# A change to a kernel

A Trainium2 kernel in raw Bass for eight cores. Each change is traced through the code before it is run; then its result is given, and at the end why.

## The inputs

From the reference program:

~~~python
kernel_name = 'mk_recurrent_d2_jaxref_1024_e987e1'
~~~

The reference program's inputs, by name, type and shape, before any split over the cores:

~~~text
L0_attn_x: float32 [8, 2048, 1024]
L0_attn_W1: float32 [1024, 4096]
L0_attn_b1: float32 [4096]
L0_attn_W2: float32 [1024, 1024]
L0_attn_b2: float32 [1024]
L0_attn_gamma: float32 [1024]
L0_attn_beta: float32 [1024]
L0_ffn_routing_token: float32 [1024]
L0_ffn_gamma_l: float32 [1024]
L0_ffn_w1_l: float32 [512, 1024]
L0_ffn_b1_l: float32 [512]
L0_ffn_w2_l: float32 [1024, 512]
L0_ffn_b2_l: float32 [1024]
L0_ffn_gamma_h: float32 [1024]
L0_ffn_w1_h: float32 [4096, 1024]
L0_ffn_b1_h: float32 [4096]
L0_ffn_w2_h: float32 [1024, 4096]
L0_ffn_b2_h: float32 [1024]
L1_attn_Wq: float32 [1024, 1024]
L1_attn_bq: float32 [1024]
L1_attn_Wk: float32 [1024, 1024]
L1_attn_bk: float32 [1024]
L1_attn_Wv: float32 [1024, 1024]
L1_attn_bv: float32 [1024]
L1_ffn_w1_w: float32 [4096, 1024]
L1_ffn_w1_s: float32 [4096]
L1_ffn_w2_w: float32 [4096, 1024]
L1_ffn_w2_s: float32 [4096]
L1_ffn_h1_w: float32 [4096, 4096]
L1_ffn_h1_s: float32 [4096]
L1_ffn_h2_w: float32 [4096, 4096]
L1_ffn_h2_s: float32 [4096]
L1_ffn_w3_w: float32 [1024, 4096]
L1_ffn_w3_s: float32 [1024]
~~~

## The kernel

This version passes the check below. Parts that the changes do not touch are left out, as marked.

~~~python
import numpy as np
import ml_dtypes
from contextlib import ExitStack
import concourse.bass as bass
import concourse.mybir as mybir
from concourse.bass_utils import run_bass_kernel_spmd
F32 = mybir.dt.float32
BF16 = mybir.dt.bfloat16
I32 = mybir.dt.int32
AF = mybir.ActivationFunctionType
AX = mybir.AxisListType
OP = mybir.AluOpType
T = 2048
D = 1024
NCH = 8
NTT = 16
# ... lines 17 to 24 left out
def build_program():
    nc = bass.Bass("TRN2", target_bir_lowering=False)
    dtn = lambda n, s, d, k: nc.dram_tensor(n, s, d, kind=k).ap()
    xtok = dtn("xtok", [T, D], F32, "ExternalInput")
# ... lines 29 to 49 left out
    xrsp = internal("xrsp", [T, D], BF16)
# ... lines 51 to 56 left out
    sgsp = internal("sgsp", [D, T], BF16).rearrange("(c p) t -> p c t", p=128)
# ... lines 58 to 74 left out
    def big(name, kb, shape, dt):
        return at(name, 7.25 + kb, shape, dt)
    psP = es.enter_context(nc.psum_tensor("psP", [128, 8, 512], F32))
    def pb(b):
        return psP[:, b, :]
    def pbh(b):
        return psP[:, b, :].bitcast(BF16)
    _streams = {}
    def stream(name):
        if name not in _streams:
            _streams[name] = Ctr(nc, es, name)
        return _streams[name]
    ct = Ctr(nc, es, "ct")
    cs = Ctr(nc, es, "cs")
    cv = Ctr(nc, es, "cv")
    cg = Ctr(nc, es, "cg")
    Q = {"t": [], "s": [], "v": [], "g": [], "y": []}
    def dma(q, st, out, in_):
        st.n += 16
        Q[q].append(lambda e, o=out, i=in_, h=st.h: e.dma_start(out=o, in_=i).then_inc(h, 16))
        return (st, st.n)
    def y_dma(st, out, in_):
        return dma("y", st, out, in_)
# ... lines 98 to 102 left out
    def g_dma(st, out, in_):
        return dma("g", st, out, in_)
    def wt(q, ctr, v):
        if v > 0:
            Q[q].append(lambda e, h=ctr.h, vv=v: e.wait_ge(h, vv))
    def tok(ctr):
        return (ctr, ctr.n)
    def wk(q, *toks):
        for t in toks:
            if t is not None:
                wt(q, t[0], t[1])
    def TN(emit): Q["t"].append(emit)
    def SN(emit): Q["s"].append(emit)
    def VN(emit): Q["v"].append(emit)
    def _inc(q, ctr, emit):
        ctr.n += 1
        Q[q].append(lambda e, f=emit: f(e).then_inc(ctr.h, 1))
        return (ctr, ctr.n)
    def TI(emit): return _inc("t", ct, emit)
    def SI(emit): return _inc("s", cs, emit)
    def VI(emit): return _inc("v", cv, emit)
    def GI(emit): return _inc("g", cg, emit)
    VD = lambda: VN(lambda v: v.drain())
    bank_free = [None] * 8
    ring = list(range(8))
    def hold(b):
        wk("t", bank_free[b])
    def take():
# ... lines 131 to 139 stand in the diff
                  ("gl", 8), ("gh", 8), ("b1l", 4), ("b2l", 8), ("b1h", 32),
                  ("bq", 8), ("bk", 8), ("bv", 8), ("w1s", 32), ("w2s", 32),
                  ("h1s", 32), ("h2s", 32), ("w3s", 8)):
        VC[nm] = _o; _o += k
    VR = {}
    _o = 0
    for nm, k in (("b1", 4096), ("b2h", 1024), ("bv", 1024), ("b2", 1024), ("rt", 1024),
                  ("b2l", 1024), ("tb", 2048)):
        VR[nm] = _o; _o += k
    vrs = lambda nm, a, b: VROW[0:1, VR[nm] + a:VR[nm] + b]
    vcol = small("vcol", [128, 288], F32)
    vcs = lambda nm, j: vcol[:, VC[nm] + j:VC[nm] + j + 1]
# ... lines 152 to 154 left out
    eye_bf = small("eye_bf", [128, 128], BF16)
    hind_bf = small("hind_bf", [128, 128], BF16)
    sel2 = small("sel2", [128, 2, 128], F32)
    bns = [small(f"bns{i}", [128, 12], F32) for i in range(2)]
    mv = small("mv", [128, 16, 2], F32)
    ve = small("ve", [128, 16, 2], F32)
    sd = small("sd", [128, 16, 2], F32)
    c16 = {nm: small("c_" + nm, [128, 16], F32) for nm in
# ... lines 163 to 184 left out
    VI(lambda v: v.tensor_copy(eye_bf[:], eye[:]))
# ... lines 186 to 194 left out
    v2 = [big(f"v2{i}", 72 + 8 * i, [128, NTT, 256], BF16) for i in range(2)]
    pt = [big(f"pt{i}", 88 + 4 * i, [128, 2048], BF16) for i in range(3)]
    b1v_bf = big("b1v_bf", 124, [1, D], BF16)
    au = big("au", 126, [128, NCH, NTT, 130], BF16)
    gl = big("gl", 158.5, [128, 4, T], BF16)
    NX = 6
    xt0 = [big(f"xt0{i}", 100 + 4 * i, [128, D], F32) for i in range(NX)]
    rtb = big("rtb", 88, [128, D], F32)
    sjunk = big("sjunk", 92, [128, D], BF16)
    w1lf = [big(f"w1lf{i}", kb, [128, 4, 512], F32) for i, kb in enumerate((80, 60))]
# ... lines 205 to 218 stand in the diff
        if tt < NTT:
            sl = tt % NX
            if x0_free[sl] is not None:
                wk("y", *x0_free[sl])
            x0_ld[tt] = y_dma(qx0[sl], xt0[sl][:], xtok[tt * 128:(tt + 1) * 128, :])
    for tt in range(4):
        load_x0(tt)
    k_rt = y_dma(stream("qrt"), rtb[:], vrs("rt", 0, 1024).partition_broadcast(128))
    w1lv = w1lT.rearrange("(c p) n -> p c n", p=128)
    qw1l = [stream("qw1l0"), stream("qw1l1")]
    ld_w1l = [y_dma(qw1l[0], w1lf[0][:], w1lv[:, 0:4, :])]
    for tt in range(4, NX):
        load_x0(tt)
    ld_w1l.append(y_dma(qw1l[1], w1lf[1][:], w1lv[:, 4:8, :]))
    wk("g", x0_ld[3])
    ld_wu[0] = g_dma(qwu[0], wuqk[0][:], Wuqk[0, :, :, :])
    ld_wv[0] = g_dma(qwv, wv2[:], Wv2[0, :, :, :])
    ld_b1v = g_dma(stream("qb1v"), b1v_bf[:], vrs("b1", 1024, 2048))
    def fold_w1l(hf):
        wk("v", ld_w1l[hf])
        for c in range(4):
            (VN if c < 3 else VI)(lambda v, c=c, hf=hf: v.tensor_scalar(
                w1l[:, 4 * hf + c, :], w1lf[hf][:, c, :], vcs("gl", 4 * hf + c), None, OP.mult))
        return tok(cv)
    bank_of = {}
    def proj_uqk(p, nm, g, half):
# ... lines 245 to 260 left out
        SI(lambda s, dst=dst, g=g, b=b, bj=bj: s.activation(
            dst[:, g * 512:(g + 1) * 512], pb(b), AF.Silu, bias=vcs("b1", bj)))
        give(b, tok(cs))
        proj_done[(p, nm, g)] = tok(cs)
    def proj_v2(p, tp, t2):
# ... lines 266 to 269 left out
        tt = 2 * tp + t2
        for c in range(NCH):
            TN(lambda t, c=c, tt=tt, t2=t2, b=b: t.matmul(
                pb(b)[:, t2 * 256:(t2 + 1) * 256], xn[:, c, tt * 128:(tt + 1) * 128], wv2[:, c, :],
                start=(c == 0), stop=False))
        (TN if t2 == 0 else TI)(lambda t, t2=t2, b=b, p=p: t.matmul(
# ... lines 276 to 280 left out
        SI(lambda s, tp=tp, b=b, p=p: s.activation(
            v2[(p // 2) % 2][:, 2 * tp:2 * tp + 2, :], pb(b).rearrange("p (t n) -> p t n", t=2), AF.Silu))
        give(b, tok(cs))
        proj_done[(p, "v")] = proj_done[(p + 1, "v")] = tok(cs)
    proj_done = {}
# ... lines 286 to 292 stand in the diff
    k_xr = {}
    R, NM, RQ, RR, NR = (c16[n] for n in ("rstd", "nmr", "rq", "rr", "nmrr"))
    def stats(bl):
        B4 = slice(4 * bl, 4 * bl + 4)
        for tt in range(4 * bl, 4 * bl + 4):
            sl = tt % NX
            bs = bns[tt % 2]
            wk("v", x0_ld[tt])
            VD()
            VN(lambda v, sl=sl, bs=bs: v.bn_stats(bs[:, 0:6], xt0[sl][:, 0:512]))
            VN(lambda v, sl=sl, bs=bs: v.bn_stats(bs[:, 6:12], xt0[sl][:, 512:1024]))
            VD()
            VN(lambda v, tt=tt, bs=bs: v.bn_aggr(mv[:, tt, :], bs[:]))
        VD()
        VN(lambda v, B4=B4: v.tensor_scalar(ve[:, B4, 0], mv[:, B4, 1], 1e-5, None, OP.add))
        VI(lambda v, B4=B4: v.tensor_copy(ve[:, B4, 1], mv[:, B4, 1]))
        wk("s", tok(cv))
        SI(lambda s, B4=B4: s.activation(sd[:, B4, :], ve[:, B4, :], AF.Sqrt))
        wk("v", tok(cs))
        VN(lambda v, B4=B4: v.reciprocal(R[:, B4], sd[:, B4, 0]))
        VD()
        VN(lambda v, B4=B4: v.scalar_tensor_tensor(NM[:, B4], mv[:, B4, 0], -1.0, R[:, B4], OP.mult, OP.mult))
        VN(lambda v, B4=B4: v.tensor_tensor(RQ[:, B4], sd[:, B4, 1], R[:, B4], OP.mult))
        VD()
        VN(lambda v, B4=B4: v.tensor_scalar(RQ[:, B4], RQ[:, B4], 1e-12 / 32.0, None, OP.max))
        VD()
        VN(lambda v, B4=B4: v.reciprocal(RQ[:, B4], RQ[:, B4]))
        VD()
        VN(lambda v, B4=B4: v.tensor_tensor(RR[:, B4], R[:, B4], RQ[:, B4], OP.mult))
        k_st[bl] = VI(lambda v, B4=B4: v.tensor_tensor(NR[:, B4], NM[:, B4], RQ[:, B4], OP.mult))
# ... lines 323 to 328 stand in the diff
            k_n = SI(lambda s, tt=tt, sl=sl, s2=s2: s.activation(
                xnb[s2][:], xt0[sl][:], AF.Identity, bias=c16["nmr"][:, tt:tt + 1],
                scale=c16["rstd"][:, tt:tt + 1]))
        else:
            wk("g", xnb_free[s2])
# ... lines 334 to 350 stand in the diff
            (TN if c < NCH - 1 else TI)(lambda t, c=c, b=b, s2=s2: t.transpose(
                pbh(b)[:, c * 128:(c + 1) * 128], xnb[s2][:, c * 128:(c + 1) * 128], eye_bf[:]))
        xnb_free[s2] = tok(ct)
        wk("v", tok(ct))
        VI(lambda v, tt=tt, b=b: v.tensor_copy(
            xn[:, :, tt * 128:(tt + 1) * 128], pbh(b).rearrange("p (c n) -> p c n", c=NCH)))
        give(b, tok(cv))
        k_xn[tt // 4] = tok(cv)
# ... lines 359 to 367 stand in the diff
        give(b, tok(cs))
        k_xr[tt // 4] = tok(cs)
        wk("v", k_rt)
        VD()
        k_s = VI(lambda v, tt=tt, sl=sl: v.scalar_tensor_tensor(
            sjunk[:], xt0[sl][:], mv[:, tt, 0:1], rtb[:], OP.subtract, OP.mult,
            accum_out=c16["sraw"][:, tt:tt + 1]))
        x0_free[sl] = (k_n, k_r, k_s)
        load_x0(tt + NX)
    def light1(bl, m):
        b = take()
        for c in range(NCH):
            (TN if c < NCH - 1 else TI)(lambda t, c=c, b=b, m=m: t.matmul(
# ... lines 381 to 383 left out
        SI(lambda s, m=m, b=b, bl=bl: s.activation(
            gl[:, m, bl * 512:(bl + 1) * 512], pb(b), AF.Gelu, bias=vcs("b1l", m)))
        give(b, tok(cs))
    stats(0)
    rows = {}
    for tt in range(2):
        rows[tt] = scale_rows(tt)
    for tt in range(4):
# ... lines 392 to 427 left out
    k_phaseA = (tok(ct), tok(cs), tok(cv), tok(cg))
# ... lines 429 to 433 left out
        TI(lambda t, b=b: t.transpose(pb(b)[0:16, 0:128], col, eye[:]))
        wk("v", tok(ct))
        VI(lambda v, b=b: v.tensor_copy(srt[:], pb(b)[0:16, 0:128]))
# ... lines 437 to 439 left out
    def routing():
# ... lines 441 to 474 left out
        for tt in range(NTT):
# ... lines 476 to 490 left out
        row_ops = [
# ... lines 492 to 494 left out
            lambda v: v.tensor_scalar(cell(3), cell(2), -1.0, float(NHEAVY), OP.mult, OP.add),
            lambda v: v.tensor_scalar(erow[:], srow[:], cell(2), None, OP.is_equal),
            lambda v: v.tensor_tensor_scan(jrow[:], erow[:], erow[:], 0.0, OP.add, OP.max),
            lambda v: v.tensor_scalar(jrow[:], jrow[:], cell(3), None, OP.is_le),
            lambda v: v.tensor_tensor(erow[:], erow[:], jrow[:], OP.mult),
            lambda v: v.tensor_scalar(jrow[:], srow[:], cell(2), None, OP.is_lt),
            lambda v: v.tensor_tensor(erow[:], erow[:], jrow[:], OP.add),
            lambda v: v.tensor_tensor_scan(jrow[:], erow[:], erow[:], 0.0, OP.add, OP.max),
            lambda v: v.tensor_tensor(row4[:], row4[:], jrow[:], OP.subtract),
            lambda v: v.scalar_tensor_tensor(jrow[:], jrow[:], -1.0, row4[:], OP.add, OP.subtract),
            lambda v: v.tensor_tensor(jrow[:], jrow[:], erow[:], OP.mult),
            lambda v: v.tensor_tensor(jrow[:], jrow[:], row4[:], OP.add)]
        for i, f in enumerate(row_ops):
            yield (0.3 if i == 3 else 4.5 if i in (5, 10) else 2.5), 0
            VD()
            VN(f)
        yield 2.5, 0
        VD()
        k = VI(lambda v: v.tensor_copy(srow[:].bitcast(I32), jrow[:]))
        wk("y", k)
        k = y_dma(stream("qr8"), dest_d, srow[:].bitcast(I32))
        wk("y", k)
# ... lines 517 to 523 stand in the diff
        qtab = stream("qtab")
        for tt in range(NTT):
            qtab.n += 16
            Q["g"].append(lambda g, tt=tt: g.indirect_dma_start(
                tab_d, bass.IndirectOffsetOnAxis(desti[:, tt:tt + 1], 0), tokid[:, tt:tt + 1], None
                ).then_inc(qtab.h, 16))
# ... lines 530 to 541 stand in the diff
            Q["g"].append(lambda g, st=st: g.indirect_dma_start(
# ... lines 543 to 549 stand in the diff
        yield 0, 16
        for c in range(NCH):
            for hf in range(2):
# ... lines 553 to 558 stand in the diff
    def cast_dram(nm, a, b):
        g_dma(qcast[nm], bdst[nm][a:b, :, :], bsrc[nm][a:b, :, :])
    cast_list = []
    for nm in ("w1", "w2"):
        cast_list += [(nm, i, i + 4) for i in range(0, 32, 4)]
    cast_list += [("h1", i, i + 1) for i in range(32)]
    def cast_next():
        if cast_list:
            wk("g", tok(ct))
            cast_dram(*cast_list.pop(0))
# ... lines 569 to 572 left out
    W2c = big("W2c", 174.5, [128, NCH, D], BF16)
    w2l = big("w2l", 190.5, [128, 4, D], BF16)
# ... lines 575 to 583 left out
        sl = j % 2
        wk("y", k, w2s_free[sl])
        w2_ld[j] = y_dma(qw2[sl], w2s[sl][:], W2d[(j % 8) * 128:(j % 8 + 1) * 128, :])
    def w2_sum(j):
        sl = j % 2
        wk("v", w2_ld[j])
        VD()
        if j == 0:
            VN(lambda v, sl=sl: v.tensor_scalar(accW[:], w2s[sl][:], vcs("gm", 0), None, OP.mult))
            VI(lambda v, sl=sl: v.tensor_scalar(accB[:], w2s[sl][:], vcs("bt", 0), None, OP.mult))
        else:
            VN(lambda v, sl=sl, j=j: v.scalar_tensor_tensor(
                accW[:], w2s[sl][:], vcs("gm", j), accW[:], OP.mult, OP.add))
            VI(lambda v, sl=sl, j=j: v.scalar_tensor_tensor(
                accB[:], w2s[sl][:], vcs("bt", j), accB[:], OP.mult, OP.add))
        w2s_free[sl] = tok(cv)
        w2_load(None)
# ... lines 601 to 603 left out
        TI(lambda t, b=b, f=f: t.matmul(pb(b), ones_f[:], accW[:, f * 512:(f + 1) * 512], start=True, stop=True))
        wk("v", tok(ct))
        VI(lambda v, b=b, f=f: v.tensor_scalar(accW[:, f * 512:(f + 1) * 512], pb(b), 1.0 / D, None, OP.mult))
        give(b, tok(cv))
    k_accW = [None]
# ... lines 609 to 611 left out
        sl = j % 2
# ... lines 613 to 615 left out
        VI(lambda v, sl=sl, c=c: v.scalar_tensor_tensor(
            W2c[:, c, :], w2s[sl][:], vcs("gm", c), accW[:], OP.mult, OP.subtract))
# ... lines 618 to 628 left out
        VI(lambda v, c=c, b=b, hf=hf: v.tensor_scalar(
            xrhT[:, c, hf * 512:(hf + 1) * 512], pbh(b)[:, 0:512], vcs("gh", c), None, OP.mult))
# ... lines 631 to 639 left out
        sl = n % 8
        wk("g", w1h_free[sl])
        w1h_ld[n] = g_dma(qw1h[sl], w1hs[sl][:], w1ht[n, :, :])
    def fills(p):
        out = []
        if p < 7:
# ... lines 646 to 654 left out
            if n % 2 == 0:
# ... lines 656 to 658 left out
                if n + 2 < 8:
                    out.append((0, lambda: load_wv(n + 2)))
            for g in range(NTG):
                for h in range(2):
                    out.append((1, lambda g=g, h=h: proj_uqk(n, "u", g, h)))
        else:
            def begin():
                wk("g", tok(ct), tok(cs), tok(cv))
                for n in range(4):
                    load_w1h(n)
            out.append((1, lambda: None))
            out.append((1, begin))
        return out
    wu_free = {}
    def load_wu(p):
        wk("g", tok(ct))
        ld_wu[p] = g_dma(qwu[p % 2], wuqk[p % 2][:], Wuqk[p, :, :, :])
    def load_wv(p):
        wk("g", tok(ct))
        ld_wv[p // 2] = g_dma(qwv, wv2[:], Wv2[p // 2, :, :, :])
    for b in range(8):
        wk("t", bank_free[b])
    ring[:] = [7]
    bank_free[7] = None
# ... lines 683 to 689 stand in the diff
    def av_unit(u):
        ents, sl, ex = u
        wk("t", ex)
        for i, (p, g, tk) in enumerate(ents):
            if tk == 0:
                wk("t", av_free[0])
            for h in range(2):
                (TI if h == 1 else TN)(lambda t, p=p, tk=tk, sl=sl, i=i, h=h: t.matmul(
# ... lines 698 to 700 left out
                    start=(tk == 0), stop=(tk == NTT - 1), tile_position=(0, 64 * h), skip_group_check=True))
            if tk == NTT - 1:
                wk("v", tok(ct), proj_done[(p, "u", g)])
                VI(lambda v, p=p, g=g: v.scalar_tensor_tensor(
                    au[:, p, 4 * g:4 * g + 4, 0:128], psP[:, 6, :].rearrange("p (t n) -> p t n", t=4), 1.0 / 2048.0,
                    u_p[p % 2][:, g * 512:(g + 1) * 512].rearrange("p (t n) -> p t n", t=4), OP.mult, OP.mult))
# ... lines 707 to 710 left out
        sl = un[0] % 3
# ... lines 712 to 726 left out
        SI(lambda s, sl=sl, n=n, base=base: s.activation(
            pt[sl][:, 0:n * 1024], psP[:, base:base + 2 * n, :], AF.Silu))
# ... lines 729 to 745 left out
    for ui, (which, ents) in enumerate(units):
# ... lines 747 to 756 left out
        while k < len(fl) and done <= tot * (step - 1) / 40.0:
# ... lines 758 to 762 left out
        for d in range(7):
            if 0 <= ui + d - 1 < len(closes) and closes[ui + d - 1]:
                room = UNIT * (d + 1)
                break
        while job is not None:
# ... lines 768 to 772 left out
            elif len(job) > 2 and (not ring or backlog + job[0] > 1.6):
                break
            elif backlog + job[0] > room + 0.6:
                break
            else:
                backlog += job[0]
# ... lines 779 to 791 stand in the diff
    w2hs = [big(f"w2hs{i}", kb, [128, 8, 512], BF16) for i, kb in enumerate((64, 80, 72))]
    c2b = big("c2b", 88, [128, D], F32)
    gjunk = big("gjunk", 92, [128, 128], F32)
# ... lines 795 to 800 stand in the diff
    w2h_ld = {}
    k_B = (tok(ct), tok(cs), tok(cv))
    for q in ("t", "s", "v", "y", "g"):
# ... lines 804 to 806 left out
    k1 = y_dma(stream("qb2h"), b2hl[:], vrs("b2h", 0, 1024).partition_broadcast(128))
    k2 = y_dma(stream("qb2l"), hidt[:], vrs("b2l", 0, 1024).partition_broadcast(128))
    k3 = y_dma(stream("qb2"), c2b[:], vrs("b2", 0, 1024).partition_broadcast(128))
    k_hl = y_dma(stream("qhl"), hrow[NHEAVY:NHEAVY + 1, :], vrs("b2l", 0, 1024))
    def load_w2h(n):
        if n >= 8:
            return
        f, j = n // 4, n % 4
        sl = n % 3
        wk("g", w2h_free[sl])
        w2h_ld[n] = g_dma(qw2h[sl], w2hs[sl][:],
                          w2hr[8 * j:8 * j + 8, :, f * 512:(f + 1) * 512].rearrange("k p n -> p k n"))
    ring[:] = list(range(8))
    for b in range(8):
        bank_free[b] = None
# ... lines 822 to 829 left out
        VN(lambda v, tt=tt, b=b: v.scalar_tensor_tensor(
            gjunk[:], pb(b)[:, 0:128], 1.0 / D, eye[:], OP.mult, OP.mult,
            accum_out=c16["ssq"][:, tt:tt + 1]))
        VI(lambda v, tt=tt, b=b: v.tensor_scalar(
            c16["mu"][:, tt:tt + 1], pb(b)[:, 128:129], 1.0 / D, None, OP.mult))
# ... lines 835 to 837 left out
    for ht in range(32):
        sl = ht % 8
        wk("t", w1h_ld[ht])
        for hf in range(2):
# ... lines 842 to 847 left out
            if ht == 30 and hf == 0:
                wk("s", k_b2)
            gh_ready[ht] = SI(lambda s, ht=ht, b=b, hf=hf: s.activation(
                gh[:, ht, hf * 512:(hf + 1) * 512], pb(b), AF.Gelu, bias=vcs("b1h", ht)))
            give(b, tok(cs))
        w1h_free[sl] = tok(ct)
        load_w1h(ht + 8)
        if ht % 2 == 1:
            gram(ht // 2)
        if ht in (2, 4):
            f = ht // 2 - 1
            b = take()
            TI(lambda t, b=b, f=f: t.matmul(pb(b), ones_f[:], accB[:, f * 512:(f + 1) * 512],
                                            start=True, stop=True))
            wk("v", tok(ct), k3)
            VI(lambda v, b=b, f=f: v.tensor_tensor(
                c2b[:, f * 512:(f + 1) * 512], c2b[:, f * 512:(f + 1) * 512], pb(b), OP.add))
            give(b, tok(cv))
        if ht == 6:
            wk("v", k1, k2)
            k_b2 = VI(lambda v: v.tensor_tensor(b2hl[:], b2hl[:], hidt[:], OP.add))
# ... lines 869 to 876 stand in the diff
    VD()
    VN(lambda v: v.tensor_tensor(c16["ra1"][:], c16["mu"][:], c16["mu"][:], OP.mult))
    VD()
    VN(lambda v: v.tensor_tensor(c16["ssq"][:], c16["ssq"][:], c16["ra1"][:], OP.subtract))
    VD()
    k = VI(lambda v: v.tensor_scalar(c16["ssq"][:], c16["ssq"][:], 1e-5, None, OP.add))
    wk("s", k)
    k = SI(lambda s: s.activation(c16["ra1"][:], c16["ssq"][:], AF.Sqrt))
    wk("v", k)
    k_rsa = VI(lambda v: v.reciprocal(c16["rsa"][:], c16["ra1"][:]))
    for q in ("v", "y"):
        wk(q, tok(ct))
    st_h = [None] * 8
    for f in range(2):
        for j in range(4):
# ... lines 892 to 896 left out
            for st in range(8):
                if j == 0:
                    hold(st)
                for kk in range(8):
                    ht = 8 * j + kk
                    (TI if kk == 7 else TN)(lambda t, st=st, ht=ht, kk=kk, sl=sl: t.matmul(
                        pb(st), gh[:, ht, st * 128:(st + 1) * 128], w2hs[sl][:, kk, :],
                        start=(ht == 0), stop=(ht == 31)))
                if j == 3:
                    wk("v", tok(ct), st_h[st])
                    VD()
                    VI(lambda v, st=st, f=f: v.tensor_tensor(
                        hst[st][:], pb(st), b2hl[:, f * 512:(f + 1) * 512], OP.add))
                    bank_free[st] = tok(cv)
                    wk("y", tok(cv))
# ... lines 912 to 1041 stand in the diff
    xn = xn1
    hA = big("hA", 32, [128, 32, QT2], BF16)
    hB = big("hB", 64, [128, 32, QT2], BF16)
    wsl = [big(f"wsl{i}", 96 + 8 * i, [128, 32, 128], BF16) for i in range(NW)]
# ... lines 1046 to 1055 left out
    v_p2 = [sba(f"v_p2{i}", [128, NTT, 128], BF16) for i in range(3)]
# ... lines 1057 to 1102 left out
        VN(lambda v, w=w, p=p: v.tensor_reduce(
            scq[w][:, p:p + 1], raw[:], axis=AX.X, op=OP.max, apply_absolute_value=True))
        VD()
        VN(lambda v, w=w, p=p: v.tensor_scalar(scq[w][:, p:p + 1], scq[w][:, p:p + 1],
                                               1.0 / 127.0, 1e-8, OP.mult, OP.max))
        VD()
        VN(lambda v, w=w, p=p: v.reciprocal(nrm[:, 15:16], scq[w][:, p:p + 1]))
# ... lines 1110 to 1119 left out
        pb = pbh(b)
# ... lines 1121 to 1127 left out
        VI(lambda v, w=w, o=o, pb=pb: v.tensor_copy(
            wT[w][:, :, o:o + 128], pb.rearrange("p (c n) -> p c n", c=NCH)))
# ... lines 1130 to 1142 left out
        VI(lambda v, w=w, dst=dst, g=g, p=p, b=b, bnm=bnm: v.tensor_scalar(
            dst[:, g * 512:(g + 1) * 512], pb(b), scq[w][:, p:p + 1], vcs(bnm, p),
            OP.mult, OP.add))
# ... lines 1146 to 1169 left out
        sl = j % 2
# ... lines 1171 to 1173 left out
        VI(lambda v, src=src, sl=sl, Gs=Gs: v.tensor_tensor(qsq[sl][:], src[:, Gs], src[:, Gs], OP.mult))
        nsq[j] = tok(cv)
    def norm_mm(p, j):
        sl = j % 2
        b = take()
        wk("t", nsq[j])
        TI(lambda t, sl=sl, b=b: t.matmul(pb(b), hind_bf[:], qsq[sl][:], start=True, stop=True))
        qsq_free[sl] = tok(ct)
        wk("v", tok(ct))
        VI(lambda v, j=j, b=b: v.reduce_max(nrm[:, j:j + 1], pb(b), axis=AX.X))
# ... lines 1184 to 1205 left out
        VI(lambda v, p=p, b=b: v.tensor_scalar(nbias[p % 2][:], pb(b)[:, 0:2], -0.125, None, OP.mult))
# ... lines 1207 to 1214 left out
            def f():
                rdy[(w, pp)] = quant_turn(w, pp)
# ... lines 1217 to 1277 left out
        VI(lambda v, b=b: v.reciprocal(rcb[:], pb(b)))
        give(b, tok(cv))
        VD()
        sl = fin_n[0] % 2
        fin_n[0] += 1
        wk("v", st_ctx[sl])
        VI(lambda v, p=p, sl=sl: v.scalar_tensor_tensor(
            cst2[sl][:], cxf[:], scq["v"][:, p:p + 1], rcb[:], OP.mult, OP.mult))
# ... lines 1286 to 1288 left out
    def attn(p, g, grp):
        n = grp_n[0]
        grp_n[0] += 1
        sl = n % 3
# ... lines 1293 to 1315 left out
        for h in range(2):
            emitter = SN if h == 0 else SI
            emitter(lambda s, p=p, sl=sl, h=h: s.activation(
                pt2[sl][:, h * 1024:(h + 1) * 1024], psP[:, 2 * h:2 * h + 2, :], AF.Exp,
                bias=nbias[p % 2][:, h:h + 1], scale=0.125))
# ... lines 1321 to 1392 left out
        sl = j % CB
# ... lines 1394 to 1401 left out
    def combo(gsrc=None, gtok=None):
# ... lines 1403 to 1405 left out
        sl = j % CB
# ... lines 1407 to 1412 left out
        VN(lambda v, oc=oc, sl=sl, g=g: v.scalar_tensor_tensor(
            cmb["r"][sl][:], cmb["c"][sl][:], vcs("bv", oc), g, OP.add, OP.mult))
        VD()
        VN(lambda v, sl=sl: v.tensor_tensor(cmb["x"][sl][:], cmb["x"][sl][:], cmb["s"][sl][:], OP.add))
        VD()
        VI(lambda v, sl=sl: v.tensor_tensor(cmb["r"][sl][:], cmb["r"][sl][:], cmb["x"][sl][:], OP.add))
        cmb["free"][sl] = tok(cv)
        wk("y", tok(cv))
        y_dma(cmb["st"][sl], yv[:, oc, Qs], cmb["r"][sl][:])
# ... lines 1422 to 1427 left out
    def wide_queue(Qi, nm, j):
        return "y" if Qi == 0 and nm == "h1" and j < NW else "g"
    def load_wide(i, Qi, nm, j):
        q = wide_queue(Qi, nm, j)
        if nm in kept and Qi == 0:
            g_dma(wstreams["g"][i][0], wsl[i][:], bsrc[nm][j, :, :])
            wk("y", tok(wstreams["g"][i][0]))
            ld = tok(wstreams["g"][i][0])
            return ld, y_dma(qkeep[i], bdst[nm][j, :, :], wsl[i][:].rearrange("p k n -> p (k n)"))
        if j == 0:
            for st in (qkeep if nm in kept else [qcast[nm]]):
# ... lines 1439 to 1445 stand in the diff
        t1_free = [None, None]
        for Qi in range(NQ2):
            Qs = slice(Qi * QT2, (Qi + 1) * QT2)
            for tt in range(4 * Qi, 4 * Qi + 4):
                wk("t", xn1_ready.get(tt))
            for h2 in range(16):
# ... lines 1452 to 1454 left out
                for hh in range(2):
                    ht = 2 * h2 + hh
                    dma(q, wstreams[q][i][hh], wsl[i][:, hh * 16:hh * 16 + 8, :], bdst["w1"][ht, :, :])
                    dma(q, wstreams[q][i][hh], wsl[i][:, hh * 16 + 8:hh * 16 + 16, :], bdst["w2"][ht, :, :])
                    ld.append(tok(wstreams[q][i][hh]))
                for hh in range(2):
                    ht = 2 * h2 + hh
                    wk("t", ld[hh])
                    bks = []
                    for m in range(2):
                        b = take()
                        bks.append(b)
                        for c in range(NCH):
                            emitter = TN if c < NCH - 1 else TI
# ... lines 1469 to 1513 left out
            for oc in range(NCH):
# ... lines 1515 to 1518 left out
                for it in range(32):
                    if oc == 0:
                        wk("t", hA_r[it])
                    emitter = TN if it < 31 else TI
# ... lines 1523 to 1525 left out
                    if it % 4 == 3 and it < 31:
                        yield 4, "o", oc
# ... lines 1528 to 1534 left out
                SI(lambda s, oc=oc, sl=sl, b=b: s.activation(
                    gst[sl][:], pb(b), AF.Silu, scale=vcs("w3s", oc)))
                give(b, tok(cs))
                if Qi < NQ2 - 1:
                    wk("y", tok(cs))
                    y_dma(qg[sl], gsp[:, oc, Qs], gst[sl][:])
                    st_g[sl] = tok(qg[sl])
                else:
                    combo(gst[sl][:], tok(cs))
# ... lines 1544 to 1558 stand in the diff
    FIRST_TOTAL = sum(x[0] for x in first)
    SECOND_TOTAL = sum(x[0] for x in second)
    FIRST_SPAN = 490.0
    SECOND_SPAN = 380.0
    SIDE_TOTAL = sum(sum(x[0] for x in prep(p)) for p in range(1, 8)) + 258 * 6
    SIDE_SPAN = 7936.0 - SECOND_SPAN
    sg = side()
# ... lines 1566 to 1572 stand in the diff
        if stage == "in":
            while f_i < len(first) and f_done + first[f_i][0] / 2 <= FIRST_TOTAL * mdone / FIRST_SPAN:
                first[f_i][1]()
                f_done += first[f_i][0]
# ... lines 1577 to 1582 stand in the diff
            s_i += 1
        closing = (stage == "h" and tile == 31) or (stage == "o" and tile == 7)
        while (nxt is not None and not closing and s_i == len(second)
               and sdone + nxt[0] / 2 <= SIDE_TOTAL * (hdone - SECOND_SPAN) / SIDE_SPAN):
            if sdone == 0:
                for b in range(5):
                    hold(b)
            nxt[1]()
            sdone += nxt[0]
            nxt = next(sg, None)
        if nxt is None and not finished:
            combo_alloc()
            for _ in range(CB - 1):
# ... lines 1596 to 1599 left out
            combo()
    assert cmb["i"] == 32
    for i in range(CB):
        wk("y", tok(cmb["st"][i]))
# ... lines 1604 to 1610 stand in the diff
        wk("y", tok(st))
    blk = es.enter_context(nc.Block())
    def runner(key):
# ... lines 1614 to 1653 left out
    for nm, k in (("L0_attn_b1", 32), ("L0_attn_b2", 8), ("L0_attn_gamma", 8), ("L0_attn_beta", 8),
                  ("L0_ffn_routing_token", 8), ("L0_ffn_gamma_l", 8), ("L0_ffn_gamma_h", 8),
                  ("L0_ffn_b1_l", 4), ("L0_ffn_b2_l", 8), ("L0_ffn_b1_h", 32),
                  ("L1_attn_bq", 8), ("L1_attn_bk", 8), ("L1_attn_bv", 8), ("L1_ffn_w1_s", 32),
                  ("L1_ffn_w2_s", 32), ("L1_ffn_h1_s", 32), ("L1_ffn_h2_s", 32), ("L1_ffn_w3_s", 8)):
# ... lines 1659 to 1687 left out
~~~

## The check

Each version is built for the chip and then run in the instruction-level simulator with its race detector on. The run must end, and the outputs must be finite and agree with the reference within bounds. A version can fail by a data race, a semaphore race, a deadlock, NaN or inf, wrong values, a read of memory that it has not written, or a refusal by the build. The simulator fills memory that was never written with NaN and refuses most reads of bytes that still belong to an earlier tile.

## Change 1, to the kernel above

~~~diff
--- before.py
+++ after.py
@@ -131,9 +131,11 @@
         b = ring.pop(0)
         hold(b)
         return b
+    retired = set()
     def give(b, t):
         bank_free[b] = t
-        ring.append(b)
+        if b not in retired:
+            ring.append(b)
     VC = {}
     _o = 0
     for nm, k in (("b1", 32), ("b2", 8), ("gm", 8), ("bt", 8), ("rt", 8),
@@ -205,14 +207,14 @@
     xrT = big("xrT", 174.5, [128, NCH, 512], BF16)
     w1l = big("w1l", 182.5, [128, NCH, 512], BF16)
     xnb = [big(f"xnb{i}", 190.5 + 2 * i, [128, D], BF16) for i in range(2)]
-    xrb = [big(f"xrb{i}", 194.5 + 2 * i, [128, D], BF16) for i in range(2)]
+    xrb = [big(f"xrb{i}", kb, [128, D], BF16) for i, kb in enumerate((194.5, 196.5, 94, 96))]
     qwu = [stream("qwu0"), stream("qwu1")]
     qwv = stream("qwv")
     ld_wu = {}
     ld_wv = {}
     GI(lambda g: g.iota(tokid[:], [[128, 16]], base=0, channel_multiplier=1))
     qx0 = [stream(f"qx0{i}") for i in range(NX)]
-    qxr = [stream("qxr0"), stream("qxr1")]
+    qxr = [stream(f"qxr{i}") for i in range(4)]
     x0_free = [None] * NX
     x0_ld = {}
     def load_x0(tt):
@@ -286,7 +288,7 @@
     au_done = {}
     VN(lambda v: v.memset(au[:, :, :, 128:130], 1.0))
     xnb_free = [None, None]
-    xrb_free = [None, None]
+    xrb_free = [None] * 4
     xrT_free = [None]
     k_st = {}
     k_xn = {}
@@ -323,6 +325,7 @@
     def scale_rows(tt):
         sl = tt % NX
         s2 = tt % 2
+        s4 = tt % 4
         wk("g", k_st[tt // 4], x0_ld[tt])
         if tt < 4:
             wk("s", k_st[0], x0_ld[tt], xnb_free[s2])
@@ -334,17 +337,18 @@
             k_n = GI(lambda g, tt=tt, sl=sl, s2=s2: g.tensor_scalar(
                 xnb[s2][:], xt0[sl][:], c16["rstd"][:, tt:tt + 1], c16["nmr"][:, tt:tt + 1],
                 OP.mult, OP.add))
-        if xrb_free[s2] is not None:
-            wk("g", *xrb_free[s2])
-        k_r = GI(lambda g, tt=tt, sl=sl, s2=s2: g.tensor_scalar(
-            xrb[s2][:], xt0[sl][:], c16["rr"][:, tt:tt + 1], c16["nmrr"][:, tt:tt + 1],
+        if xrb_free[s4] is not None:
+            wk("g", *xrb_free[s4])
+        k_r = GI(lambda g, tt=tt, sl=sl, s4=s4: g.tensor_scalar(
+            xrb[s4][:], xt0[sl][:], c16["rr"][:, tt:tt + 1], c16["nmrr"][:, tt:tt + 1],
             OP.mult, OP.add))
         wk("y", k_r)
-        st = y_dma(qxr[s2], xrsp[tt * 128:(tt + 1) * 128, :], xrb[s2][:])
+        st = y_dma(qxr[s4], xrsp[tt * 128:(tt + 1) * 128, :], xrb[s4][:])
         return k_n, k_r, st
     def turn_rows(tt, k_n, k_r, st):
         sl = tt % NX
         s2 = tt % 2
+        s4 = tt % 4
         b = take()
         wk("t", k_n)
         for c in range(NCH):
@@ -359,9 +363,9 @@
         b = take()
         wk("t", k_r)
         for c in range(NCH):
-            (TN if c < NCH - 1 else TI)(lambda t, c=c, b=b, s2=s2: t.transpose(
-                pbh(b)[:, c * 128:(c + 1) * 128], xrb[s2][:, c * 128:(c + 1) * 128], eye_bf[:]))
-        xrb_free[s2] = (tok(ct), st)
+            (TN if c < NCH - 1 else TI)(lambda t, c=c, b=b, s4=s4: t.transpose(
+                pbh(b)[:, c * 128:(c + 1) * 128], xrb[s4][:, c * 128:(c + 1) * 128], eye_bf[:]))
+        xrb_free[s4] = (tok(ct), st)
         wk("s", tok(ct), xrT_free[0])
         SI(lambda s, tt=tt, b=b: s.copy(
             xrT[:, :, (tt % 4) * 128:(tt % 4 + 1) * 128], pbh(b).rearrange("p (c n) -> p c n", c=NCH)))
@@ -517,7 +521,11 @@
         k = y_words(stream("qr9"), desti[:], dest_d.rearrange("o (t p) -> p (o t)", p=128))
         w2_load(tok(cv))
         w2_load(None)
-        yield 0, 18
+        for j in range(8):
+            yield 0, 3
+            yield 2.8, 0
+            w2_sum(j)
+        k_accW[0] = tok(cv)
         wk("v", k)
         VI(lambda v: v.tensor_scalar(hdi[:], desti[:], NHEAVY, None, OP.min))
         wk("g", k)
@@ -530,12 +538,9 @@
         k_rows = tok(cv)
         wk("y", tok(qtab))
         k = y_words(stream("qr10"), sidx[:], tab_d[0:NHEAVY, :].rearrange("(t p) o -> p (t o)", p=128))
-        for j in range(8):
-            yield 2.8, 0
-            w2_sum(j)
-        k_accW[0] = tok(cv)
+        yield 0, 16
         wk("g", k, k_rows)
-        wk("g", (qxr[0], qxr[0].n), (qxr[1], qxr[1].n))
+        wk("g", *[tok(st) for st in qxr])
         qxg = stream("qxg")
         for st in range(8):
             qxg.n += 16
@@ -543,7 +548,6 @@
                 xrg[st][:], None, xrsp, bass.IndirectOffsetOnAxis(sidx[:, st:st + 1], 0)
                 ).then_inc(qxg.h, 16))
         k_gather[0] = tok(qxg)
-        yield 0, 8
         for f in range(2):
             yield 0.7, 0, 1
             w2_mean(f)
@@ -553,6 +557,7 @@
                 yield 0.8, 0, 1
                 heavy_turn(c, hf)
         for j in range(8, 16):
+            yield 0, 3
             yield 1.5, 0
             w2_centre(j)
     qcast = {nm: stream("qcast_" + nm) for nm in bsrc}
@@ -683,7 +688,7 @@
     SETS = (0, 4)
     set_free = [None, None]
     pt_free = [None] * 3
-    wk("s", *k_phaseA)
+    wk("s", *k_phaseA, *[tok(st) for st in qxr])
     av_free = [None]
     pend = []
     un = [0]
@@ -779,13 +784,15 @@
             job = next(rg, None)
             if job is None:
                 print("side jobs end at unit", ui, "of", len(units))
-        if ui % 8 == 4 and len(cast_list) > 8:
+        if ui % 7 == 4:
             cast_next()
     while job is not None:
         job = next(rg, None)
     while k < len(fl):
         fl[k][1]()
         k += 1
+    while cast_list:
+        cast_next()
     while pend:
         av_unit(pend.pop(0))
     gh = big("gh", 0, [128, 32, NHEAVY], BF16)
@@ -795,6 +802,17 @@
     b2hl = big("b2hl", 96, [128, D], F32)
     hidt = big("hidt", 60, [128, D], F32)
     hst = [big(f"hst{i}", 100 + 2 * i, [128, 512], F32) for i in range(8)]
+    tail_hg = [big(f"hg{i}", kb, [128, D], F32) for i, kb in enumerate((64, 68, 40, 44))]
+    tail_xt = [big(f"xt{i}", kb, [128, D], F32) for i, kb in enumerate((72, 76, 32, 36))]
+    qxt = [stream(f"qxt{i}") for i in range(4)]
+    xt_ld = {}
+    xt_free = [None] * 4
+    def xt_load(tt):
+        if tt >= NTT:
+            return
+        sl = tt if tt < 4 else tt % 2
+        wk("g", xt_free[sl])
+        xt_ld[tt] = g_dma(qxt[sl], tail_xt[sl][:], xtok[tt * 128:(tt + 1) * 128, :])
     qw2h = [stream(f"qw2h{i}") for i in range(3)]
     qhst = [stream(f"qhst{i}") for i in range(8)]
     w2h_free = [None] * 3
@@ -869,8 +887,8 @@
         if ht == 8:
             wk("g", tok(ct), tok(cv))
             g_dma(stream("qw2l"), w2l[:], w2lT.rearrange("(c p) n -> p c n", p=128))
-        if ht in (14, 20):
-            load_w2h((14, 20).index(ht))
+        if ht in (10, 15):
+            load_w2h((10, 15).index(ht))
         if ht == 28:
             w2h_free[2] = tok(ct)
             load_w2h(2)
@@ -912,130 +930,189 @@
                     st_h[st] = y_dma(qhst[st], hrow[st * 128:(st + 1) * 128, f * 512:(f + 1) * 512], hst[st][:])
             w2h_free[sl] = tok(ct)
             load_w2h(n + 3)
-            if j == 1:
-                for _ in range(4):
-                    cast_next()
+            if f == 1 and j == 1:
+                wk("g", tok(ct))
+                for tt in range(2):
+                    xt_load(tt)
+    hg, xt = tail_hg, tail_xt
+    sv = [big(f"sv{i}", kb, [128, D], F32) for i, kb in enumerate((80, 52))]
+    lg = [big(f"lg{i}", kb, [128, D], F32) for i, kb in enumerate((84, 48))]
+    sgb = [big(f"sgb{i}", kb, [128, D], BF16) for i, kb in enumerate((92, 56))]
+    xn1b = [big(f"xn1b{i}", kb, [128, D], BF16) for i, kb in enumerate((94, 58))]
+    sgt = [big(f"sgt{i}", kb, [128, NCH, 128], BF16) for i, kb in enumerate((124, 60))]
     xn1 = big("xn1", 0, [128, NCH, T], BF16)
-    hg = [big(f"hg{i}", 64 + 4 * i, [128, D], F32) for i in range(2)]
-    xt = [big(f"xt{i}", 72 + 4 * i, [128, D], F32) for i in range(2)]
-    sv = big("sv", 80, [128, D], F32)
-    lg = big("lg", 84, [128, D], F32)
-    sgb = big("sgb", 92, [128, D], BF16)
-    xn1b = big("xn1b", 94, [128, D], BF16)
-    sgt = big("sgt", 124, [128, NCH, 128], BF16)
-    qhg = [stream("qhg0"), stream("qhg1")]
-    qxt = [stream("qxt0"), stream("qxt1")]
-    qsg = stream("qsg")
+    qhg = [stream(f"qhg{i}") for i in range(4)]
+    qsg = [stream(f"qsg{i}") for i in range(2)]
     k_C = (tok(ct), tok(cs), tok(cv))
-    wk("y", *k_C)
     wk("g", *k_C)
     wk("g", k_hl, *st_h)
     hg_ld = {}
-    xt_ld = {}
-    hg_free = [None, None]
-    xt_free = [None, None]
-    st_sg = [None]
-    turned = [None]
+    hg_free = [None] * 4
+    st_sg = [None, None]
     xn1_ready = {}
-    def tail_load(tt):
+    tl = {}
+    two = lambda tt: tt % 2 if tt < 4 else 0
+    four = lambda tt: tt if tt < 4 else tt % 2
+    def hg_load(tt):
         if tt >= NTT:
             return
-        sl = tt % 2
+        sl = four(tt)
         wk("g", hg_free[sl])
         qhg[sl].n += 16
         Q["g"].append(lambda g, tt=tt, sl=sl: g.indirect_dma_start(
             hg[sl][:], None, hrow, bass.IndirectOffsetOnAxis(hdi[:, tt:tt + 1], 0)).then_inc(qhg[sl].h, 16))
         hg_ld[tt] = tok(qhg[sl])
-        wk("g", xt_free[sl])
-        xt_ld[tt] = g_dma(qxt[sl], xt[sl][:], xtok[tt * 128:(tt + 1) * 128, :])
-    def tail_turn(tt, k_x, k_sg):
+    def t_light(tt, bks):
+        tl[tt] = {"b": bks}
+        for f in range(2):
+            hold(bks[2 + f])
+            for c in range(4):
+                (TN if c < 3 else TI)(lambda t, c=c, f=f, tt=tt, b=bks[2 + f]: t.matmul(
+                    pb(b), gl[:, c, tt * 128:(tt + 1) * 128], w2l[:, c, f * 512:(f + 1) * 512],
+                    start=(c == 0), stop=(c == 3)))
+        tl[tt]["l"] = tok(ct)
+    def t_proj(tt):
+        for f in range(2):
+            b = tl[tt]["b"][f]
+            hold(b)
+            for c in range(NCH):
+                (TN if c < NCH - 1 else TI)(lambda t, c=c, f=f, tt=tt, b=b: t.matmul(
+                    pb(b), au[:, c, tt, 0:128], W2c[:, c, f * 512:(f + 1) * 512],
+                    start=(c == 0), stop=(c == NCH - 1)))
+        tl[tt]["w"] = tok(ct)
+    def t_gate(tt):
+        i, sl, bks = two(tt), four(tt), tl[tt]["b"]
+        wk("v", tl[tt]["l"], hg_ld[tt])
+        VD()
+        for f in range(2):
+            (VN if f == 0 else VI)(lambda v, f=f, sl=sl, i=i, b=bks[2 + f]: v.tensor_tensor(
+                lg[i][:, f * 512:(f + 1) * 512], pb(b), hg[sl][:, f * 512:(f + 1) * 512], OP.add))
+        bank_free[bks[2]] = bank_free[bks[3]] = hg_free[sl] = tok(cv)
+        wk("s", tok(cv))
+        tl[tt]["g"] = SI(lambda s, i=i: s.activation(lg[i][:], lg[i][:], AF.Silu))
+        if tt >= 2:
+            hg_load(tt + 2)
+    def t_scale(tt):
+        i, bks = two(tt), tl[tt]["b"]
+        wk("v", tl[tt]["w"])
+        VD()
+        for f in range(2):
+            (VN if f == 0 else VI)(lambda v, f=f, tt=tt, i=i, b=bks[f]: v.scalar_tensor_tensor(
+                sv[i][:, f * 512:(f + 1) * 512], pb(b), c16["rsa"][:, tt:tt + 1],
+                c2b[:, f * 512:(f + 1) * 512], OP.mult, OP.add))
+        bank_free[bks[0]] = bank_free[bks[1]] = tok(cv)
+    def t_join(tt):
+        i = two(tt)
+        wk("v", tl[tt]["g"], sg_turned.get(i))
+        VD()
+        tl[tt]["sg"] = VI(lambda v, i=i: v.tensor_tensor(sgb[i][:], sv[i][:], lg[i][:], OP.mult))
+    def t_stats(tt):
+        i, sl = two(tt), four(tt)
+        wk("v", xt_ld[tt])
+        VD()
+        VN(lambda v, sl=sl, i=i: v.tensor_tensor(xt[sl][:], xt[sl][:], sgb[i][:], OP.add))
+        VD()
+        bs = bns[tt % 2]
+        VN(lambda v, sl=sl, bs=bs: v.bn_stats(bs[:, 0:6], xt[sl][:, 0:512]))
+        VN(lambda v, sl=sl, bs=bs: v.bn_stats(bs[:, 6:12], xt[sl][:, 512:1024]))
+        VD()
+        VN(lambda v, tt=tt, bs=bs: v.bn_aggr(mv[:, tt, :], bs[:]))
+        VD()
+        tl[tt]["sd"] = VI(lambda v, tt=tt: v.tensor_scalar(
+            c16["sd1"][:, tt:tt + 1], mv[:, tt, 1:2], 1e-5, None, OP.add))
+    def t_root(tt, n):
+        wk("s", tl[tt]["sd"])
+        k = SI(lambda s, a=tt - n + 1, e=tt + 1: s.activation(c16["ra1"][:, a:e], c16["sd1"][:, a:e], AF.Sqrt))
+        for t in range(tt - n + 1, tt + 1):
+            tl[t]["ro"] = k
+    def t_bias(tt, n):
+        wk("v", tl[tt]["ro"])
+        VN(lambda v, a=tt - n + 1, e=tt + 1: v.reciprocal(c16["rr"][:, a:e], c16["ra1"][:, a:e]))
+        VD()
+        k = VI(lambda v, a=tt - n + 1, e=tt + 1: v.scalar_tensor_tensor(
+            c16["nm1"][:, a:e], mv[:, a:e, 0], -1.0, c16["rr"][:, a:e], OP.mult, OP.mult))
+        for t in range(tt - n + 1, tt + 1):
+            tl[t]["nm"] = k
+    def t_norm(tt):
+        i, sl = two(tt), four(tt)
+        wk("s", tl[tt]["nm"], x_turned.get(i))
+        tl[tt]["x"] = xt_free[sl] = SI(lambda s, tt=tt, sl=sl, i=i: s.activation(
+            xn1b[i][:], xt[sl][:], AF.Identity, bias=c16["nm1"][:, tt:tt + 1], scale=c16["rr"][:, tt:tt + 1]))
+        if tt >= 2:
+            xt_load(tt + 2)
+    x_turned = {}
+    sg_turned = {}
+    def t_turn_x(tt):
+        i = two(tt)
         b = take()
-        wk("t", k_x)
+        wk("t", tl[tt]["x"])
         for c in range(NCH):
-            (TN if c < NCH - 1 else TI)(lambda t, c=c, b=b: t.transpose(
-                pbh(b)[:, c * 128:(c + 1) * 128], xn1b[:, c * 128:(c + 1) * 128], eye_bf[:]))
+            (TN if c < NCH - 1 else TI)(lambda t, c=c, b=b, i=i: t.transpose(
+                pbh(b)[:, c * 128:(c + 1) * 128], xn1b[i][:, c * 128:(c + 1) * 128], eye_bf[:]))
+        x_turned[i] = tok(ct)
         wk("v", tok(ct))
         VI(lambda v, tt=tt, b=b: v.tensor_copy(
             xn1[:, :, tt * 128:(tt + 1) * 128], pbh(b).rearrange("p (c n) -> p c n", c=NCH)))
         give(b, tok(cv))
         xn1_ready[tt] = tok(cv)
+    def t_turn_sg(tt):
+        i = two(tt)
         b = take()
-        wk("t", k_sg)
+        wk("t", tl[tt]["sg"])
         for c in range(NCH):
-            (TN if c < NCH - 1 else TI)(lambda t, c=c, b=b: t.transpose(
-                pbh(b)[:, c * 128:(c + 1) * 128], sgb[:, c * 128:(c + 1) * 128], eye_bf[:]))
-        turned[0] = tok(ct)
-        wk("s", tok(ct), st_sg[0])
-        SI(lambda s, b=b: s.copy(sgt[:], pbh(b).rearrange("p (c n) -> p c n", c=NCH)))
+            (TN if c < NCH - 1 else TI)(lambda t, c=c, b=b, i=i: t.transpose(
+                pbh(b)[:, c * 128:(c + 1) * 128], sgb[i][:, c * 128:(c + 1) * 128], eye_bf[:]))
+        sg_turned[i] = tok(ct)
+        wk("s", tok(ct), st_sg[i])
+        SI(lambda s, b=b, i=i: s.copy(sgt[i][:], pbh(b).rearrange("p (c n) -> p c n", c=NCH)))
         give(b, tok(cs))
         wk("g", tok(cs))
-        st_sg[0] = g_dma(qsg, sgsp[:, :, tt * 128:(tt + 1) * 128], sgt[:])
-    due = []
-    def tail(tt):
-        sl = tt % 2
-        for b in range(4):
-            hold(b)
-        for f in range(2):
-            for c in range(4):
-                (TN if c < 3 else TI)(lambda t, c=c, f=f, tt=tt: t.matmul(
-                    pb(2 + f), gl[:, c, tt * 128:(tt + 1) * 128], w2l[:, c, f * 512:(f + 1) * 512],
-                    start=(c == 0), stop=(c == 3)))
-        k_l = tok(ct)
-        for f in range(2):
-            for c in range(NCH):
-                (TN if c < NCH - 1 else TI)(lambda t, c=c, f=f, tt=tt: t.matmul(
-                    pb(f), au[:, c, tt, 0:128], W2c[:, c, f * 512:(f + 1) * 512],
-                    start=(c == 0), stop=(c == NCH - 1)))
-        k_w = tok(ct)
-        if due:
-            tail_turn(*due.pop())
-        wk("v", k_l, hg_ld[tt])
-        VD()
-        for f in range(2):
-            (VN if f == 0 else VI)(lambda v, f=f, sl=sl: v.tensor_tensor(
-                lg[:, f * 512:(f + 1) * 512], pb(2 + f), hg[sl][:, f * 512:(f + 1) * 512], OP.add))
-        bank_free[2] = bank_free[3] = hg_free[sl] = tok(cv)
-        wk("s", tok(cv))
-        k_g = SI(lambda s: s.activation(lg[:], lg[:], AF.Silu))
-        wk("v", k_w)
-        for f in range(2):
-            (VN if f == 0 else VI)(lambda v, f=f, tt=tt: v.scalar_tensor_tensor(
-                sv[:, f * 512:(f + 1) * 512], pb(f), c16["rsa"][:, tt:tt + 1],
-                c2b[:, f * 512:(f + 1) * 512], OP.mult, OP.add))
-        bank_free[0] = bank_free[1] = tok(cv)
-        wk("v", k_g, turned[0])
-        VD()
-        k_sg = VI(lambda v: v.tensor_tensor(sgb[:], sv[:], lg[:], OP.mult))
-        wk("v", xt_ld[tt])
-        VD()
-        VN(lambda v, sl=sl: v.tensor_tensor(xt[sl][:], xt[sl][:], sgb[:], OP.add))
-        VD()
-        bs = bns[0]
-        VN(lambda v, sl=sl: v.bn_stats(bs[:, 0:6], xt[sl][:, 0:512]))
-        VN(lambda v, sl=sl: v.bn_stats(bs[:, 6:12], xt[sl][:, 512:1024]))
-        VD()
-        VN(lambda v, tt=tt: v.bn_aggr(mv[:, tt, :], bs[:]))
-        VD()
-        k = VI(lambda v, tt=tt: v.tensor_scalar(c16["sd1"][:, tt:tt + 1], mv[:, tt, 1:2], 1e-5, None, OP.add))
-        wk("s", k)
-        k = SI(lambda s, tt=tt: s.activation(c16["ra1"][:, tt:tt + 1], c16["sd1"][:, tt:tt + 1], AF.Sqrt))
-        wk("v", k)
-        VN(lambda v, tt=tt: v.reciprocal(c16["rr"][:, tt:tt + 1], c16["ra1"][:, tt:tt + 1]))
-        VD()
-        k = VI(lambda v, tt=tt: v.scalar_tensor_tensor(
-            c16["nm1"][:, tt:tt + 1], mv[:, tt, 0:1], -1.0, c16["rr"][:, tt:tt + 1], OP.mult, OP.mult))
-        wk("s", k, turned[0])
-        k_x = SI(lambda s, tt=tt, sl=sl: s.activation(
-            xn1b[:], xt[sl][:], AF.Identity, bias=c16["nm1"][:, tt:tt + 1], scale=c16["rr"][:, tt:tt + 1]))
-        xt_free[sl] = k_x
-        tail_load(tt + 2)
-        due.append((tt, k_x, k_sg))
-    ring[:] = [5, 6, 7]
-    tail_load(0)
-    tail_load(1)
+        st_sg[i] = g_dma(qsg[i], sgsp[:, :, tt * 128:(tt + 1) * 128], sgt[i][:])
+    for tt in (0, 1):
+        hg_load(tt)
+    for tt in (2, 3):
+        hg_load(tt)
+    for tt in (2, 3):
+        xt_load(tt)
     wk("t", k_rsa, tok(stream("qw2l")), k_W2c[0])
-    for tt in range(5):
-        tail(tt)
+    QUAD = ((0, 1, 2, 3), (4, 5, 6, 7))
+    ring[:] = []
+    def turn_with(f, tt, b):
+        ring.append(b)
+        f(tt)
+        ring.remove(b)
+    for tt in (0, 1):
+        t_light(tt, QUAD[tt])
+        t_proj(tt)
+    for tt in (0, 1):
+        t_gate(tt)
+        t_scale(tt)
+    for tt in (2, 3):
+        t_light(tt, QUAD[tt - 2])
+        t_proj(tt)
+    for tt in (0, 1):
+        t_join(tt)
+        t_stats(tt)
+    t_root(1, 2)
+    for tt in (2, 3):
+        t_gate(tt)
+        t_scale(tt)
+    t_bias(1, 2)
+    for tt in (0, 1):
+        t_norm(tt)
+        turn_with(t_turn_sg, tt, 2 + 4 * tt)
+    for tt in (2, 3):
+        t_join(tt)
+        t_stats(tt)
+    t_root(3, 2)
+    for tt in (0, 1):
+        turn_with(t_turn_x, tt, 3 + 4 * tt)
+    t_bias(3, 2)
+    for tt in (2, 3):
+        t_norm(tt)
+        turn_with(t_turn_sg, tt, 0 + 4 * (tt - 2))
+    for tt in (2, 3):
+        turn_with(t_turn_x, tt, 1 + 4 * (tt - 2))
     QT2 = 512
     NQ2 = T // QT2
     NW = 3
@@ -1439,7 +1516,7 @@
                 wk("g", tok(st))
                 wk(q, tok(st))
         return dma(q, wstreams[q][i][0], wsl[i][:], bdst[nm][j, :, :]), None
-    wk("y", *k_C, *st_h, tok(qcast["w1"]), tok(qcast["w2"]))
+    wk("y", *k_C, *st_h, tok(qcast["w1"]), tok(qcast["w2"]), hg_ld[3])
     def main():
         hA_r = [None] * 32
         hB_r = [None] * 32
@@ -1544,15 +1621,29 @@
                     gcomb[sl] = tok(cv)
                 yield 4, "o", oc
     gcomb = [None, None]
-    first = []
-    for tt in range(5, NTT):
-        first.append((10, lambda tt=tt: tail(tt)))
-    first.append((3, lambda: tail_turn(*due.pop())))
+    first = [(1, lambda: wk("v", tok(ct), tok(cs), *st_sg))]
+    for tt in range(4, NTT + 1):
+        steps = []
+        if tt < NTT:
+            steps.append((8, lambda tt=tt: t_light(tt, (0, 1, 2, 3))))
+        if tt > 4:
+            steps.append((4, lambda tt=tt: t_turn_x(tt - 1)))
+        if tt < NTT:
+            steps.append((16, lambda tt=tt: t_proj(tt)))
+        if tt > 4:
+            steps.append((4, lambda tt=tt: t_turn_sg(tt - 1)))
+        if tt < NTT:
+            for f in (t_gate, t_scale, t_join, t_stats):
+                steps.append((4, lambda f=f, tt=tt: f(tt)))
+            steps.append((4, lambda tt=tt: t_root(tt, 1)))
+            steps.append((4, lambda tt=tt: t_bias(tt, 1)))
+            steps.append((4, lambda tt=tt: t_norm(tt)))
+        first += steps
     def open_attention():
         k = (tok(ct), tok(cs), tok(cv))
-        wk("y", *k, st_sg[0])
+        wk("y", *k, *st_sg)
         wk("v", *k)
-        wk("s", *k, *st_h, st_sg[0], *[xt_ld[t] for t in (14, 15)])
+        wk("s", *k, *st_h, *st_sg, *[xt_ld[t] for t in (14, 15)])
         wk("t", *[xn1_ready[t] for t in range(4, NTT)])
         issue_raw(0)
     second = [(0, open_attention)] + prep(0)
@@ -1566,7 +1657,7 @@
     nxt = next(sg)
     f_i = f_done = s_i = s_done = mdone = hdone = sdone = 0
     finished = False
-    ring[:] = [5, 6, 7]
+    ring[:] = [4, 5, 6, 7]
     wk("s", *st_h)
     for step, stage, tile in main():
         mdone += step
@@ -1577,6 +1668,9 @@
                 f_i += 1
             continue
         hdone += step
+        retired.add(4)
+        if 4 in ring:
+            ring.remove(4)
         while s_i < len(second) and s_done + second[s_i][0] / 2 <= SECOND_TOTAL * hdone / SECOND_SPAN:
             second[s_i][1]()
             s_done += second[s_i][0]
@@ -1604,7 +1698,7 @@
     for i in range(2):
         wk("y", st_g[i])
         wk("y", st_ctx[i])
-    wk("y", st_sg[0], *st_h, tok(ct), tok(cs), tok(cv), tok(cg))
+    wk("y", *st_sg, *st_h, tok(ct), tok(cs), tok(cv), tok(cg))
     for nm in qcast:
         wk("y", tok(qcast[nm]))
     for st in qkeep:
~~~

### Trace

1. Hunks in order.
- `retired` and `give`: a retired bank does not return to `ring`.
- `xrb`, `qxr`, `xrb_free`: two slots become four, the new ones at 94 and 96 KiB.
- `scale_rows`/`turn_rows`: index `s4`.
- `routing`: the `w2_sum` loop moves before `hdi`, waits are spread out, and the gather waits on all `qxr`.
- ScalarE waits on `qxr` before attention.
- `cast_next`: every seventh unit, then drained.
- `tail_hg`/`tail_xt`: four slots each, with `qxt`.
- `load_w2h` at ht 10 and 15. `xt_load(0)` and `xt_load(1)` at f=1, j=1.
- `tail` splits into `t_*` stages, tiles 0 to 3 in pairs on banks 0-3 and 4-7.
- `wk("y", ..., hg_ld[3])`. `first` is rebuilt. `open_attention` and the end wait on `*st_sg`. The ring becomes `[4,5,6,7]`, with bank 4 retired later.

2. New `xrb` bytes. [128,1024] BF16 is 2 KiB per partition, so the slots are 94-96 and 96-98. `rtb` is 88-92, `sjunk` 92-94, `xt0[0]` starts at 100, and `w1lf[0]` is 80-88. No printed phase A tile overlaps; lines 187-194 are left out. The later owners are `pt[1]` 92-96 and `pt[2]` 96-100, written by ScalarE. Could a pending xrsp store still read them? `wk("s", *k_phaseA, *[tok(st) for st in qxr])` covers both the PE reads and the stores.

3. `xrb` reuse. Tile 4 takes slot 0 and waits on `xrb_free[0]` = (ct after tile 0's transposes, st 16 on qxr0). Its store follows `k_r`, so qxr0 never has two increments in flight. The last tile, 15, uses slot 3 after tile 11. The gather of `xrsp` waits on all four streams, so all sixteen stores are covered.

4. Routing. Does `w2_sum` in front of `hdi` lose a wait? It waits `w2_ld[j]` itself and drains. Its y loads wait on earlier V tokens, and `k` was issued on y before these. `wk("v", k)` still precedes `hdi`. `k_rows` remains a token after `hdi`, and the number of `w2_load(None)` calls is unchanged. `sidx` still waits for `qtab`. `k_accW` now comes earlier, and its consumers come later still.

5. Casts. `cast_list` has 8+8+32 = 48 entries and is empty after the units. Each cast waits only for an emitted ct. `load_wide` at j=0 waits on the stream total, and y waits on `qcast["w1"]` and `qcast["w2"]`. Removing the calls at j==1 leaves no cast missing.

6. `load_w2h(0)` and `load_w2h(1)` earlier, into 64-72 and 80-88. All queues waited at `k_B`, and g waits `tok(ct), tok(cv)` at ht 8, after `hidt` and `accB` were used at ht 6 and 4. The `w1hs` addresses are left out. Those slots stay live past ht 20, so an overlap would already have broken the old loads at 14 and 20. Moving to 10 and 15 crosses no printed use.

7. `xt_load(0/1)` into 72-80, the bytes of `w2hs[2]`. At f=1, j=1, n=5 and n%3=2. Slots for n=6 and 7 are 0 and 1, and `load_w2h(8)` returns. `wk("g", tok(ct))` covers the PE reads of n=5, so the slot is dead.

8. Other new tail bytes. `gh` is 0-64. xt[2], xt[3], hg[2], hg[3] at 32-48 are loaded on g after `k_C`. hg[0], hg[1] at 64-72 replace `w2hs[0]`, last used at n=6, also under `k_C`. lg[1] 48-52 is first written by V in `t_gate(1)`, after `tl[1]["l"]`, a ct beyond every `gh` matmul. sv[1] 52-56 waits on `"w"`. sgb[1] 56-58, xn1b[1] 58-60 and sgt[1] 60-62 follow through V and ct. `xn1` ends at 32.

9. Prelude slots and banks.
- Tile 2 uses i=0, sl=2. `t_gate(2)` overwrites lg[0] after `t_join(0)` on V, with a drain between. `t_join(2)` waits `sg_turned[0]`, set by the turn of tile 0 just before.
- `t_norm(2)` waits `x_turned[0]`, also already set.
- Bank 2 for sg turn 0 waits `t_gate(2)`. Bank 3 for the x turn comes after the same gate. Turns of tiles 2 and 3 use banks 0, 1, 4, 5, released by `t_scale(2)` and `t_scale(3)`.
- `turn_with` pops, gives and removes the bank, leaving an empty ring.

10. Loads. `t_gate(2)` issues hg 4 into slot 0, guarded by tile 0's `hg_free`; `t_gate(4)` issues 6 into slot 0. `t_norm(2)` issues xt 4 into slot 0 after norm 0. Tile 15 uses slot 1, and loads 16 and 17 return. Each stream's earlier DMA is consumed before the next is issued, so no increment is ambiguous.

11. Same-engine V hazards. `t_join` → `t_stats`: VD before reading sgb. Add → bn_stats → bn_aggr → sd1: VD between each. The paired `t_root(1,2)` waits the second `sd`, hence both columns. `t_bias`: reciprocal, VD, product; shapes [128,2] on both sides. `ra1` was read for `rsa` before these V tokens. The Trainium skill says a drain is not a fence for scalar pointers without a wait or intervening op, but the new pointers `rr` and `nm1` go to ScalarE through a semaphore.

12. `hA` is 32-64 and overlaps the second slots. Is V ordered after PE reads of sgb[1] and xn1b[1] and after the sgt[1] store? The first entry of `first` is `wk("v", tok(ct), tok(cs), *st_sg)`. FIRST_TOTAL = 1+52+11·60+8 = 721; with mdone=4 the quota is 5.9, so it is emitted at the first yield. Could `hA` be written before that? Lines 1469-1513 are left out. Even then, the first rows sit on xt[2], whose ScalarE read precedes `xn1_ready[3]`, which PE waited for. sgt[1] is under rows 28-29, far later. If V writes `hA`, this closes.

13. `first` steady state. Tile 5: `t_turn_x(4)`, then `t_turn_sg(4)`, before join and norm 5 on slot 0. The last pass, tt=16, holds only the two turns of tile 15; its threshold is near mdone 489. `t_light(4)` holds banks 2 and 3, freed by the tile 0 turns; `t_proj(4)` holds 0 and 1, freed by the tile 2 turns.

14. Bank 4. If it is held when retired, `give` sets `bank_free[4]` and does not append. The side work holds `range(5)` only after hdone passes 380, so the final token is seen.

15. Deadlock. Every new wait names a token already emitted, `hg_ld[3]` on y included, so emission order is a valid execution order. Seven extra semaphores are added; the total cannot be formed.

16. Weighing. No fault was found. The riskiest access is `hA` over the second tail slots, closed by the V wait heading `first`; next is `pt` over xrb[2] and xrb[3], closed by the `qxr` wait. Hidden addresses and the hidden writer of `hA` leave some doubt. The forecast is a pass.

Verdict before the run: it passes the check (chance of passing: 80 in 100).

### Result

The version passed the check. It also gave the right result on a Trainium2 chip.

## Why change 1 passed

A near version failed with a data race:

~~~text
RaceCondition: Single-core race (core 0)
WRITE(pt2_94) without proper synchronization with prior op READ(xrb3_115) that updates qxr3 to 64, but this WRITE only waited on qxr3 >= 48. The prior op is SDMA packets on HWDGE queue of SP (qSPDynamicHW) engines 0,1,2,3,4,5,6,7,8,9,10,11,12,13,14,15 (#36 on engine 0).
Prior Instruction I-33942 :  SP DMACopy out=[dt.bfloat16@xrsp_set+1966080:[[1024, 128], [1, 1024]]] in=[dt.bfloat16@xrb3_115_set:[[1024, 128], [1, 1024]]] queue=qSPDynamicHW mode=Copy oob_is_err=True cce_op=AluOpType.bypass single_packet=False ant_dge_precooked=True  update:S[qxr3]+=16
[cut]
~~~

From that version to this one:

~~~diff
--- before.py
+++ after.py
@@ -689,5 +689,5 @@
     set_free = [None, None]
     pt_free = [None] * 3
-    wk("s", *k_phaseA)
+    wk("s", *k_phaseA, *[tok(st) for st in qxr])
     av_free = [None]
     pend = []
~~~

The easiest place to break was the reuse of the bytes under the new `xrb` slots. `xrb[2]` and `xrb[3]` lie at 94-96 and 96-98 KiB. `pt[1]` and `pt[2]` cover 92-96 and 96-100, and ScalarE writes them in attention. The old second slot ended at 198.5 KiB, so no store could collide with `pt` there.

`k_phaseA` holds only ct, cs, cv and cg. Those tokens show that the engines are done, but not that a DMA which they have not waited for has finished reading its source. Tile 15 uses slot 3, and its store is the fourth on `qxr3`, so completion is 4·16 = 64. The GpSimd scale of tile 15 waited for tile 11's store, which likely explains the inherited 48.

The near version lacks only `*[tok(st) for st in qxr]` in the ScalarE wait. Its message names `WRITE(pt2_94)` against `READ(xrb3_115)`, with `qxr3 >= 48` seen and 64 needed. The output offset 1966080 is 15·128·1024, which is tile 15. With the added tokens ScalarE waits for 64 before any `pt` write.

The rule that engine tokens by themselves do not cover the read of a DMA that those engines have not waited for comes from the code and the message. The Trainium skill's DMA page adds that only the full increment means the DMA is done.

The trace in hindsight. Step 2 decided it: it asked whether a store could still read the bytes and quoted the wait that the near version lacks. Step 3's chain up to tile 15 gives the 64.

One step is false. Step 11 says the skill holds that "a drain is not a fence for scalar pointers"; that page speaks of the automatic flush after each op, not of an explicit `v.drain()`. Nothing turned on it.

Recounted and right: 48 casts, FIRST_TOTAL 721, quota 5.9, seven added semaphores, threshold near 489.

Step 2 rested partly on left-out lines 187-194, step 6 on unseen `w1hs` addresses, and step 12 on the hidden writer of `hA`. The pass settles all three for the simulator; the right chip result agrees.

To carry over. When a staging buffer that a DMA reads is moved under a later tile, check that the later writer is ordered after the last store of each slot is complete, as here by a wait for its full count on each slot's semaphore, besides the engine tokens.
